# A change to a kernel

A Trainium2 kernel in Tile for eight cores. Each change is traced through the code before it is run; then its result is given, and at the end why.

## The kernel

This version passes the check below.

~~~python
import concourse.bass as bass
import concourse.tile as tile
from concourse import mybir
F32 = mybir.dt.float32
BF = mybir.dt.bfloat16
ALU = mybir.AluOpType
AF = mybir.ActivationFunctionType
AX = mybir.AxisListType
ET = mybir.EngineType
ALLC = ("core_a", "core_b", "hbm")
GROUPS = [list(range(8))]
NB = 2
S = 2048
SCALE = 1.0 / (32.0 ** 0.5)
C6 = (1.0 / 6.0) * (1.0 + 2.0 ** -22)
def input_shard_spec():
    return {
        "x": (ALLC, None, None),
        "ctx_1024": (ALLC, None, None),
        "L0_ffn_w_gate": (ALLC, None),
        "L0_ffn_w_up": (ALLC, None),
        "L0_ffn_w_down": (ALLC, None),
    }
def kernel(tc, ins, outs):
    nc = tc.nc
    out = outs[0]
    V, A, P, T, SY = nc.vector, nc.scalar, nc.gpsimd, nc.tensor, nc.sync
    from contextlib import ExitStack
    with ExitStack() as st:
        sb = st.enter_context(tc.sbuf_pool(name="sb", bufs=1))
        sb2 = st.enter_context(tc.sbuf_pool(name="sb2", bufs=2))
        sbc = st.enter_context(tc.sbuf_pool(name="sbc", bufs=8))
        ps_o = st.enter_context(tc.psum_pool(name="ps_o", bufs=2))
        ps_w = st.enter_context(tc.psum_pool(name="ps_w", bufs=2))
        att = ExitStack()
        ps_s = att.enter_context(tc.psum_pool(name="ps_s", bufs=1))
        sb3 = att.enter_context(tc.sbuf_pool(name="sb3", bufs=2))
        sb4 = att.enter_context(tc.sbuf_pool(name="sb4", bufs=1))
        tp = [None, None]
        ms = st.enter_context(tc.manual_schedule(engines={ET.PE, ET.Activation, ET.DVE, ET.Pool}))
        ident = sb.tile([128, 128], BF, name="ident")
        P.memset(ident[:], 1.0)
        P.affine_select(out=ident[:], in_=ident[:], compare_op=ALU.is_equal, fill=0.0, base=0,
                        pattern=[[-1, 128]], channel_multiplier=1)
        mhalf = sb.tile([128, 2], F32, name="mhalf")
        P.memset(mhalf[:], -0.5)
        nmask = sb.tile([128, 128], BF, name="nmask")
        P.memset(nmask[:], 0.0)
        P.affine_select(out=nmask[:], in_=nmask[:], compare_op=ALU.is_ge, fill=-1e30, base=0,
                        pattern=[[1, 128]], channel_multiplier=-1)
        VVt = [sb4.tile([128, 4, 16, 33], BF, name=f"VV{i}") for i in range(2)]
        for t in VVt:
            P.memset(t[:, :, :, 32:33], 1.0)
        xs = sb.tile([128, NB, 512], BF, name="xs")
        ctx_raw = []
        def load_ctx(n, split=1):
            src = ins["ctx_1024"][n // 4, :, :].rearrange("(p n) h -> p n h", n=16)
            t = sbc.tile([128, 4, 512], BF, name="ctxraw")
            w = 4 // split
            c = n % 4
            for i in range(split):
                SY.dma_start(out=t[:, i * w:(i + 1) * w, :], in_=src[:, c * 4 + i * w:c * 4 + (i + 1) * w, :])
            ctx_raw.append(t)
        def load_w(key, rr=None):
            t = sb.tile([128, 4, 512], BF, name=dict(L0_attn_wo="w_L0_xattn_wq").get(key, "w_" + key))
            ap = ins[key]
            flat = ap.rearrange(rr) if rr else ap
            SY.dma_start(out=t[:], in_=flat.rearrange("(k p) n -> p k n", p=128))
            return t
        load_ctx(0, 2)
        xsrc = ins["x"][:, :, :].rearrange("b p h -> p b h")
        A.dma_start(out=xs[:, 0, :], in_=xsrc[:, 0, :])
        rowsA = sb.tile([8, 128], BF, name="rowsA")
        rowsB = sb.tile([36, 128], BF, name="rowsB")
        r0 = 0
        OFF = {}
        for key, nr in [("L0_xattn_bk", 4), ("L0_xattn_bq", 4), ("L0_xattn_bv", 4), ("L0_attn_ln1_scale", 4),
                        ("L0_attn_ln1_bias", 4), ("L0_attn_ln2_scale", 4), ("L0_attn_ln2_bias", 4), ("L0_attn_b1", 16)]:
            OFF[key] = r0
            r0 += nr
        def load_row(eng, key, nr):
            o = OFF[key]
            dst = rowsA[o:o + nr, :] if o < 8 else rowsB[o - 8:o - 8 + nr, :]
            eng.dma_start(out=dst, in_=ins[key][:].rearrange("(g p) -> g p", p=128))
        load_row(A, "L0_xattn_bk", 4)
        load_row(A, "L0_xattn_bq", 4)
        A.dma_start(out=xs[:, 1, :], in_=xsrc[:, 1, :])
        wk = load_w("L0_xattn_wk")
        wq = load_w("L0_xattn_wq")
        wv = load_w("L0_xattn_wv")
        for n in range(1, 4):
            load_ctx(n)
        for key, nr in [("L0_xattn_bv", 4), ("L0_attn_ln1_scale", 4), ("L0_attn_ln1_bias", 4), ("L0_attn_ln2_scale", 4),
                        ("L0_attn_ln2_bias", 4), ("L0_attn_b1", 16)]:
            load_row(SY, key, nr)
        wsh = sb.tile([128, 4096], BF, name="gat")
        gsh = wsh[0:88, 0:1024].rearrange("p (j h) -> p j h", j=2)
        ush = wsh[0:88, 1024:2048].rearrange("p (j h) -> p j h", j=2)
        dsh = wsh[0:64, 2048:3456]
        SY.dma_start(out=gsh, in_=ins["L0_ffn_w_gate"][:, :].rearrange("(p j) h -> p j h", j=2))
        SY.dma_start(out=ush, in_=ins["L0_ffn_w_up"][:, :].rearrange("(p j) h -> p j h", j=2))
        SY.dma_start(out=dsh, in_=ins["L0_ffn_w_down"][:, :])
        load_ctx(4)
        load_ctx(5)
        wo = load_w("L0_xattn_wo")
        bo_b = sb.tile([128, 512], BF, name="bo_b")
        SY.dma_start(out=bo_b[:], in_=ins["L0_xattn_bo"][:].unsqueeze(0).broadcast_to([128, 512]))
        b2_b = sb.tile([128, 512], BF, name="b2_b")
        SY.dma_start(out=b2_b[:], in_=ins["L0_attn_b2"][:].unsqueeze(0).broadcast_to([128, 512]))
        aq = load_w("L0_attn_wq", "d h m -> d (h m)")
        ak = load_w("L0_attn_wk", "d h m -> d (h m)")
        av = load_w("L0_attn_wv", "d h m -> d (h m)")
        load_ctx(6)
        load_ctx(7)
        ao = load_w("L0_attn_wo", "h m d -> (h m) d")
        w1, w2 = [], []
        for c in range(4):
            t = sbc.tile([128, 4, 512], BF, name="ctxraw")
            SY.dma_start(out=t[:], in_=ins["L0_attn_w1"][:, c * 512:(c + 1) * 512].rearrange("(k p) n -> p k n", p=128))
            w1.append(t)
        for c in range(4):
            t = sbc.tile([128, 4, 512], BF, name="ctxraw")
            SY.dma_start(out=t[:], in_=ins["L0_attn_w2"][c * 512:(c + 1) * 512, :].rearrange("(k p) n -> p k n", p=128))
            w2.append(t)
        cols = sb.tile([128, 44], F32, name="cols")
        def col(key, i):
            o = OFF[key] + i
            return cols[:, o:o + 1]
        def ln_stats(src, tag):
            st6 = sb2.tile([128, 6], F32, name="st6")
            V.bn_stats(st6[:], src)
            mv = sb2.tile([128, 2], F32, name="mv")
            V.bn_aggr(mv[:], st6[:])
            return mv
        def rstd_of(mv, specs, tag):
            n = len(specs)
            ve = sb2.tile([128, n], F32, name="ve")
            for i, (m, a) in enumerate(specs):
                V.tensor_scalar(out=ve[:, i:i + 1], in0=mv[:, 1:2], scalar1=m, scalar2=a, op0=ALU.mult, op1=ALU.add)
            r = sb2.tile([128, n], F32, name="rstd")
            P.tensor_tensor(out=r[:], in0=ve[:], in1=mhalf[:, 0:n], op=ALU.pow)
            return r
        def quant_scale(src, npart, n, b=0):
            nb = n // 16
            s3 = src.rearrange("p (b k) -> p b k", k=16)
            am = sb2.tile([npart, nb], F32, name=f"q_am{b}")
            V.tensor_reduce(out=am[:], in_=s3, axis=AX.X, op=ALU.max, apply_absolute_value=True)
            sc = sb2.tile([npart, nb], F32, name=f"q_sc{b}")
            V.tensor_scalar(out=sc[:], in0=am[:], scalar1=C6, scalar2=1e-12, op0=ALU.mult, op1=ALU.max)
            inv = sb2.tile([npart, nb], F32, name=f"q_inv{b}")
            V.reciprocal(inv[:], sc[:])
            bc = lambda t: t[:].unsqueeze(2).broadcast_to([npart, nb, 16])
            return s3, bc(sc), bc(inv)
        def quant_fin(a, m, sc, dst, E):
            for _ in range(2):
                V.scalar_tensor_tensor(out=a, in0=m, scalar=6291456.0, in1=a, op0=ALU.max, op1=ALU.subtract)
            E.tensor_tensor(out=dst.rearrange("p (b k) -> p b k", k=16), in0=a.rearrange("p (b k) -> p b k", k=16), in1=sc, op=ALU.mult)
        QT, xnTs, xns = [None, None], [None, None], [None, None]
        def q_ln(b):
            mv = ln_stats(xs[:, b, :], "q")
            r = rstd_of(mv, [(1.0, 1e-5)], "q")
            xn = xns[b] = sb2.tile([128, 512], BF, name="xn")
            V.tensor_scalar(out=xn[:], in0=xs[:, b, :], scalar1=mv[:, 0:1], scalar2=r[:, 0:1], op0=ALU.subtract, op1=ALU.mult)
        def q_tr(b):
            p = ps_w.tile([128, 4, 128], BF, name="pw")
            for i in range(4):
                T.transpose(p[:, i, :], xns[b][:, i * 128:(i + 1) * 128], ident[:])
            xnTs[b] = sb2.tile([128, 4, 128], BF, name="xnT")
            V.tensor_copy(xnTs[b][:], p[:])
        def q_mm(b):
            pq = ps_w.tile([128, 4, 128], F32, name="pw")
            for g in range(4):
                for k in range(4):
                    T.matmul(pq[:, g, :], lhsT=wq[:, k, g * 128:(g + 1) * 128], rhs=xnTs[b][:, k, :], start=(k == 0), stop=(k == 3))
            QT[b] = sb.tile([128, 4, 128], BF, name=f"QT{b}")
            for g in range(4):
                V.tensor_scalar(out=QT[b][:, g, :], in0=pq[:, g, :], scalar1=col("L0_xattn_bq", g), scalar2=None, op0=ALU.add)
        KTs, VVs, cTs, Os = {}, {}, {}, [None, None]
        def pT(n, hp):
            def f():
                if hp == 0:
                    cTs[n] = sb3.tile([128, 4, 512], BF, name="ctxT")
                p = ps_w.tile([128, 2, 512], BF, name="pw")
                for hh in range(2):
                    for j in range(4):
                        T.transpose(p[:, hh, j * 128:(j + 1) * 128],
                                    ctx_raw[n][:, j, (hp * 2 + hh) * 128:(hp * 2 + hh + 1) * 128], ident[:])
                V.tensor_copy(cTs[n][:, hp * 2:hp * 2 + 2, :], p[:])
            return f
        def pK(n, g):
            def f():
                if g == 0:
                    KTs[n] = sb3.tile([128, 4, 512], BF, name="KT")
                p = ps_w.tile([128, 512], F32, name="pw")
                for k in range(4):
                    T.matmul(p[:], lhsT=wk[:, k, g * 128:(g + 1) * 128], rhs=cTs[n][:, k, :], start=(k == 0), stop=(k == 3))
                if n == 0 or g == 2:
                    V.tensor_scalar(out=KTs[n][:, g, :], in0=p[:], scalar1=col("L0_xattn_bk", g), scalar2=None, op0=ALU.add)
                else:
                    A.activation(out=KTs[n][:, g, :], in_=p[:], func=AF.Identity, bias=col("L0_xattn_bk", g))
            return f
        def pV(n, j):
            def f():
                VVs[n] = VVt[n % 2]
                p = ps_w.tile([128, 512], F32, name="pw")
                for k in range(4):
                    T.matmul(p[:], lhsT=cTs[n][:, k, j * 128:(j + 1) * 128], rhs=wv[:, k, :], start=(k == 0), stop=(k == 3))
                src = p[:].rearrange("p (h d) -> p h d", d=32)
                V.tensor_copy(VVs[n][:, j, :, 0:32], src)
            return f
        def scores(n, j):
            b = n // 4
            sps = ps_s.tile([128, 4, 512], F32, name="S")
            for g in range(4):
                for r in range(4):
                    T.matmul(sps[:, r, g * 128:(g + 1) * 128], lhsT=KTs[n][32 * r:32 * r + 32, g, j * 128:j * 128 + 128],
                             rhs=QT[b][32 * r:32 * r + 32, g, :], start=True, stop=True)
            pr = sb3.tile([128, 4, 4, 128], BF, name="Pr")
            A.activation(out=pr[:].rearrange("p r g q -> p r (g q)"), in_=sps[:], func=AF.Exp, scale=SCALE)
            return pr
        def pv(n, j, pr):
            b, kt = n // 4, (n % 4) * 4 + j
            if kt == 0:
                Os[b] = [ps_o.tile([128, 512], F32, name="Ob") for _ in range(2)]
            O = Os[b]
            for r in range(4):
                for g in range(4):
                    h = 4 * g + r
                    slot = r * 4 + g
                    o = O[slot // 8][:, (slot % 8) * 33:(slot % 8) * 33 + 33]
                    T.matmul(o, lhsT=pr[:, r, g, :], rhs=VVs[n][:, j, h, :], start=(kt == 0 and slot % 8 == 0), stop=(kt == 15),
                             skip_group_check=True)
        def heads_out(O, dst):
            d5 = dst.rearrange("p (g r d) -> p r g d", g=4, r=4)
            for bk in range(2):
                o4 = O[bk][:, 0:264].rearrange("p (s d) -> p s d", d=33)
                rl = sb2.tile([128, 8], F32, name="rl")
                V.reciprocal(rl[:], o4[:, :, 32])
                for rr in range(2):
                    V.tensor_tensor(out=d5[:, bk * 2 + rr], in0=o4[:, rr * 4:rr * 4 + 4, 0:32],
                                    in1=rl[:, rr * 4:rr * 4 + 4].unsqueeze(2).broadcast_to([128, 4, 32]), op=ALU.mult)
        wmine = sb.tile([128, 2112], BF, name="wmine")
        wall = sb.tile([128, 8, 2112], BF, name="wall")
        def ffn_weights():
            qa = sb.tile([88, 1024], F32, name="qa_w")
            qm = sb.tile([88, 1024], F32, name="qm_w")
            jobs = [(wsh[0:88, 0:1024], 88, 1024), (wsh[0:88, 1024:2048], 88, 1024),
                    (wsh[0:64, 2048:2752], 64, 704), (wsh[0:64, 2752:3456], 64, 704)]
            for i, (qd, npt, n) in enumerate(jobs):
                yield
                s3, sc, inv = quant_scale(qd, npt, n)
                a, m = qa[0:npt, 0:n], qm[0:npt, 0:n]
                a3 = a.rearrange("p (b k) -> p b k", k=16)
                P.tensor_tensor(out=a3, in0=s3, in1=inv, op=ALU.mult)
                yield
                yield
                A.activation(out=m, in_=a, func=AF.Abs, scale=4194304.0)
                P.tensor_scalar(out=m, in0=m, scalar1=6291456.0, scalar2=None, op0=ALU.max)
                P.tensor_tensor(out=a, in0=a, in1=m, op=ALU.add)
                P.tensor_tensor(out=a, in0=a, in1=m, op=ALU.subtract)
                P.tensor_tensor(out=qd.rearrange("p (b k) -> p b k", k=16), in0=a3, in1=sc, op=ALU.mult)
            yield
            for i in range(2):
                qd = wsh[0:88, i * 1024:(i + 1) * 1024]
                dst = wmine[:, i * 704:(i + 1) * 704].rearrange("p (k c j) -> p j k c", k=4, j=2)
                for j in range(2):
                    p = ps_w.tile([128, 4, 88], BF, name="pw")
                    for k in range(4):
                        T.transpose(p[:, k, :], qd[:, j * 512 + k * 128:j * 512 + (k + 1) * 128], ident[0:88, 0:88])
                    V.tensor_copy(dst[:, j], p[:])
                    yield
            yield
            yield
            dst = wmine[:, 1408:2112].rearrange("p (i d) -> p i d", d=64)
            p = ps_w.tile([128, 11, 64], BF, name="pw")
            for i in range(11):
                T.transpose(p[:, i, :], dsh[:, i * 128:(i + 1) * 128], ident[0:64, 0:64])
            V.tensor_copy(dst, p[:])
            yield
            with tc.collective(replica_groups=GROUPS, shared_outs=[wall[:]], sems=1) as cc:
                (recv,) = cc.sems
                inc = cc.remote_dma_broadcast_einops(wall[:], wmine[:], remote_sem=recv, repeat="R p f -> S p R f")
                cc.wait_inc(recv, inc, acquire=[wall[:]])
        outs_sb = sb.tile([128, NB, 512], BF, name="outs_sb")
        sbt2 = [None, None]
        ps_t = [None]
        late = [False]
        ffnA = {}
        def tail(b):
            sbt = tp[b]
            cnt = [0]
            def wt(sh, dt=F32):
                cnt[0] += 1
                if b == 0:
                    return ps_w.tile(sh, dt, name="pw")
                if cnt[0] % (4 if late[0] else 3) == 1:
                    return ps_o.tile(sh, dt, name="Ob")
                if late[0] and cnt[0] % 4 == 3:
                    return ps_w.tile(sh, dt, name="pw")
                return ps_t[0].tile(sh, dt, name="pt")
            def warm(n):
                if b == 1:
                    p = wt([128, 512])
                    for _ in range(n):
                        T.matmul(p[:], lhsT=ident[:], rhs=wo[:, 0, :], start=True, stop=True)
            def tr4(src, n=4):
                p = wt([128, n, 128], BF)
                for i in range(n):
                    T.transpose(p[:, i, :], src[:, i * 128:(i + 1) * 128], ident[:])
                return p
            def affine4(dst, p, s, o):
                for k in range(4):
                    if k < 2:
                        V.tensor_scalar(out=dst[:, k, :], in0=p[:, k, :], scalar1=col(s, k), scalar2=col(o, k), op0=ALU.mult, op1=ALU.add)
                    else:
                        A.activation(out=dst[:, k, :], in_=p[:, k, :], func=AF.Identity, scale=col(s, k), bias=col(o, k))
            def halves(dst, p):
                V.tensor_copy(dst[:, 0:2], p[:, 0:2])
                A.copy(dst[:, 2:4], p[:, 2:4])
            xb = sbt.tile([128, 512], F32, name="xb")
            P.tensor_tensor(out=xb[:], in0=xs[:, b, :], in1=bo_b[:], op=ALU.add)
            va = sbt.tile([128, 16, 33], BF, name="va")
            P.memset(va[:, :, 32:33], 1.0)
            ao_ = sbt.tile([128, 512], BF, name="ao_")
            heads_out(Os[b], ao_[:])
            warm(5)
            if b == 1:
                dm = sb2.tile([128, 1], F32, name="dm")
                A.activation(out=dm[:], in_=cols[:, 0:1], func=AF.Gelu_apprx_tanh)
            yield
            p = tr4(ao_[:])
            aoT = sbt.tile([128, 4, 128], BF, name="aoT")
            for k in range(4):
                if k < 2:
                    V.tensor_scalar(out=aoT[:, k, :], in0=p[:, k, :], scalar1=col("L0_xattn_bv", k), scalar2=None, op0=ALU.add)
                else:
                    A.activation(out=aoT[:, k, :], in_=p[:, k, :], func=AF.Identity, bias=col("L0_xattn_bv", k))
            yield
            pw = wt([128, 512])
            for k in range(4):
                T.matmul(pw[:], lhsT=aoT[:, k, :], rhs=wo[:, k, :], start=(k == 0), stop=(k == 3))
            warm(10)
            x1 = sbt.tile([128, 512], F32, name="x1")
            V.tensor_tensor(out=x1[:], in0=pw[:], in1=xb[:], op=ALU.add)
            mv = ln_stats(x1[:], "l1")
            r = rstd_of(mv, [(1.0, 1e-5), (1.0 + 1e-6, 1e-11)], "l1")
            yield
            z = sbt.tile([128, 512], BF, name="z")
            V.tensor_scalar(out=z[:], in0=x1[:], scalar1=mv[:, 0:1], scalar2=r[:, 1:2], op0=ALU.subtract, op1=ALU.mult)
            y0 = sbt.tile([128, 512], F32, name="y0")
            P.tensor_scalar(out=y0[:], in0=x1[:], scalar1=mv[:, 0:1], scalar2=r[:, 0:1], op0=ALU.subtract, op1=ALU.mult)
            base = sbt.tile([128, 512], F32, name="xb")
            P.tensor_tensor(out=base[:], in0=x1[:], in1=b2_b[:], op=ALU.add)
            yield
            p = tr4(z[:])
            zT = sbt.tile([128, 4, 128], BF, name="zT")
            affine4(zT, p, "L0_attn_ln1_scale", "L0_attn_ln1_bias")
            yield
            qk = []
            for w, nm in ((aq, "fq"), (ak, "fk")):
                pq = wt([128, 4, 128])
                for g in range(4):
                    for k in range(4):
                        T.matmul(pq[:, g, :], lhsT=w[:, k, g * 128:(g + 1) * 128], rhs=zT[:, k, :], start=(k == 0), stop=(k == 3))
                f = sbt.tile([128, 4, 128], BF, name=nm)
                V.tensor_scalar(out=f[:], in0=pq[:], scalar1=0.0, scalar2=0.001, op0=ALU.max, op1=ALU.add)
                qk.append(f)
            yield
            fq, fk = qk
            pv_ = wt([128, 512])
            for k in range(4):
                T.matmul(pv_[:], lhsT=zT[:, k, :], rhs=av[:, k, :], start=(k == 0), stop=(k == 3))
            A.copy(va[:, :, 0:32], pv_[:].rearrange("p (h d) -> p h d", d=32))
            yield
            am = sbt.tile([128, 4, 4, 128], BF, name="am")
            for rr in range(4):
                bank = wt([128, 512])
                T.matmul(bank[:].rearrange("p (g q) -> p g q", g=4), lhsT=ident[:], rhs=nmask[:].unsqueeze(1).broadcast_to([128, 4, 128]),
                         start=True, stop=False, skip_group_check=True)
                for g in range(4):
                    T.matmul(bank[:, g * 128:(g + 1) * 128], lhsT=fk[32 * rr:32 * rr + 32, g, :],
                             rhs=fq[32 * rr:32 * rr + 32, g, :], start=False, stop=True, skip_group_check=True)
                dst = am[:, rr].rearrange("p g q -> p (g q)")
                if rr % 2 == 0:
                    V.tensor_scalar(out=dst, in0=bank[:], scalar1=0.0, scalar2=None, op0=ALU.max)
                else:
                    A.activation(out=dst, in_=bank[:], func=AF.Relu)
                if rr % 2:
                    yield
            O = [wt([128, 512]) for _ in range(2)]
            for rr in range(4):
                for g in range(4):
                    slot = rr * 4 + g
                    T.matmul(O[slot // 8][:, (slot % 8) * 33:(slot % 8) * 33 + 33], lhsT=am[:, rr, g, :], rhs=va[:, 4 * g + rr, :],
                             start=True, stop=True, skip_group_check=True)
            at = sbt.tile([128, 512], BF, name="ao_")
            heads_out(O, at[:])
            warm(4)
            yield
            p = tr4(at[:])
            atT = sbt.tile([128, 4, 128], BF, name="aoT")
            halves(atT, p)
            yield
            pw = wt([128, 512])
            for k in range(4):
                T.matmul(pw[:], lhsT=atT[:, k, :], rhs=ao[:, k, :], start=(k == 0), stop=(k == 3))
            warm(10)
            xa = sbt.tile([128, 512], F32, name="xa")
            V.tensor_tensor(out=xa[:], in0=pw[:], in1=y0[:], op=ALU.add)
            mv = ln_stats(xa[:], "l2")
            r = rstd_of(mv, [(1.0, 1e-6)], "l2")
            P.tensor_tensor(out=base[:], in0=base[:], in1=xa[:], op=ALU.add)
            yield
            y = sbt.tile([128, 512], BF, name="z")
            V.tensor_scalar(out=y[:], in0=xa[:], scalar1=mv[:, 0:1], scalar2=r[:, 0:1], op0=ALU.subtract, op1=ALU.mult)
            yield
            p = tr4(y[:])
            yT = sbt.tile([128, 4, 128], BF, name="zT")
            affine4(yT, p, "L0_attn_ln2_scale", "L0_attn_ln2_bias")
            warm(2)
            yield
            u = sbt.tile([128, 16, 128], BF, name="u")
            o1 = OFF["L0_attn_b1"]
            for mq in range(4):
                pm = wt([128, 4, 128])
                for mi in range(4):
                    for k in range(4):
                        T.matmul(pm[:, mi, :], lhsT=w1[mq][:, k, mi * 128:(mi + 1) * 128], rhs=yT[:, k, :], start=(k == 0), stop=(k == 3))
                V.tensor_tensor(out=u[:, mq * 4:mq * 4 + 4, :], in0=pm[:],
                                in1=cols[:, o1 + mq * 4:o1 + mq * 4 + 4].unsqueeze(2).broadcast_to([128, 4, 128]), op=ALU.add)
                if b == 1:
                    A.activation(out=u[:, mq * 4:mq * 4 + 4, :], in_=u[:, mq * 4:mq * 4 + 4, :], func=AF.Gelu_apprx_tanh)
                yield
            if b == 0:
                A.activation(out=u[:], in_=u[:], func=AF.Gelu_apprx_tanh)
                yield
            pw = wt([128, 512])
            for m in range(16):
                T.matmul(pw[:], lhsT=u[:, m, :], rhs=w2[m // 4][:, m % 4, :], start=(m == 0), stop=(m == 15))
                if m == 7:
                    yield
            if b == 1:
                dm = sb2.tile([128, 1], F32, name="dm")
                A.activation(out=dm[:], in_=cols[:, 0:1], func=AF.Silu)
            warm(20)
            x2 = sbt.tile([128, 512], F32, name="x1")
            V.tensor_tensor(out=x2[:], in0=pw[:], in1=base[:], op=ALU.add)
            mv = ln_stats(x2[:], "l3")
            r = rstd_of(mv, [(1.0, 1e-5)], "l3")
            yield
            x3 = sbt.tile([128, 512], F32, name="xb")
            V.tensor_scalar(out=x3[:], in0=x2[:], scalar1=mv[:, 0:1], scalar2=r[:, 0:1], op0=ALU.subtract, op1=ALU.mult)
            xq = sbt.tile([128, 512], BF, name="z")
            qa = sbt.tile([128, 512], F32, name="xa")
            s3, sc, inv = quant_scale(x3[:], 128, 512, b)
            yield
            V.tensor_tensor(out=qa[:].rearrange("p (b k) -> p b k", k=16), in0=s3, in1=inv, op=ALU.mult)
            A.activation(out=x3[:], in_=qa[:], func=AF.Abs, scale=4194304.0)
            yield
            quant_fin(qa[:], x3[:], sc, xq[:], V)
            yield
            p = tr4(xq[:])
            xqT = sbt.tile([128, 4, 128], BF, name="zT")
            halves(xqT, p)
            yield
            hq = sbt.tile([128, 1408], BF, name="hq")
            hqT = sbt.tile([128, 11, 128], BF, name="hqT")
            hs = {}
            def gu_mm(rp):
                pg, pu = wt([128, 352]), wt([128, 352])
                for p, o in ((pg, 0), (pu, 704)):
                    for k in range(4):
                        T.matmul(p[:].rearrange("p (a c) -> p a c", a=2), lhsT=xqT[:, k, :],
                                 rhs=wall[:, 2 * rp:2 * rp + 2, o + k * 176:o + (k + 1) * 176], start=(k == 0), stop=(k == 3))
                return pg, pu
            def gu_s(rp, pg, pu):
                th = sbt2[b].tile([128, 352], F32, name="th")
                if b == 0:
                    A.activation(out=th[:], in_=pg[:], func=AF.Tanh, scale=0.5)
                else:
                    A.activation(out=th[:], in_=pg[:], func=AF.Silu)
                hs[rp] = (th, pg, pu)
            def gu_a(rp):
                th, pg, pu = hs[rp]
                h = sbt2[b].tile([128, 352], F32, name="h")
                if b == 0:
                    V.scalar_tensor_tensor(out=h[:], in0=th[:], scalar=1.0, in1=pg[:], op0=ALU.add, op1=ALU.mult)
                    V.scalar_tensor_tensor(out=h[:], in0=h[:], scalar=0.5, in1=pu[:], op0=ALU.mult, op1=ALU.mult)
                else:
                    V.tensor_tensor(out=h[:], in0=th[:], in1=pu[:], op=ALU.mult)
                s3, sc, inv = quant_scale(h[:], 128, 352, b)
                a = th[:]
                P.tensor_tensor(out=a.rearrange("p (b k) -> p b k", k=16), in0=s3, in1=inv, op=ALU.mult)
                hs[rp] = (a, h[:], sc)
            def gu_c(rp):
                a, m, sc = hs[rp]
                A.activation(out=m, in_=a, func=AF.Abs, scale=4194304.0)
            def gu_b(rp):
                a, m, sc = hs[rp]
                quant_fin(a, m, sc, hq[:, rp * 352:(rp + 1) * 352], P if b == 1 and rp < 3 else V)
            def gu_t(rp):
                done, new = rp * 352 // 128, (rp + 1) * 352 // 128
                p = tr4(hq[:, done * 128:new * 128], new - done)
                A.copy(hqT[:, done:new, :], p[:])
            def down(rp, pw):
                for i in range(rp * 352 // 128, (rp + 1) * 352 // 128):
                    T.matmul(pw[:], lhsT=hqT[:, i, :], rhs=wall[:, :, 1408 + i * 64:1408 + (i + 1) * 64], start=(i == 0), stop=(i == 10))
            def fin(pw):
                V.tensor_tensor(out=outs_sb[:, b, :], in0=pw[:], in1=x2[:], op=ALU.add)
            if b == 0:
                ffnA.update(mm=gu_mm, s=gu_s, a=gu_a, c=gu_c, b=gu_b, t=gu_t, down=down, fin=fin, wt=wt)
                yield "ffn"
                return
            for rp in range(4):
                gu_s(rp, *gu_mm(rp))
            gu_a(0)
            gu_c(0)
            for rp in range(4):
                if rp < 3:
                    gu_a(rp + 1)
                    gu_c(rp + 1)
                gu_b(rp)
                if rp > 0:
                    gu_t(rp - 1)
                if rp == 1:
                    pw = wt([128, 512])
                if rp > 1:
                    down(rp - 2, pw)
            gu_t(3)
            down(2, pw)
            down(3, pw)
            fin(pw)
        def gather_out(b):
            gat = sb.tile([128, 8, 512], BF, name="gat")
            with tc.collective(replica_groups=GROUPS, shared_outs=[gat[:]], sems=1) as cc:
                (recv,) = cc.sems
                inc = cc.remote_dma_broadcast_einops(gat[:], outs_sb[:, b, :], remote_sem=recv, repeat="R p f -> S p R f")
                cc.wait_inc(recv, inc, acquire=[gat[:]])
            SY.dma_start(out=out[:, :, :].rearrange("(r b) p h -> b p r h", b=NB)[b], in_=gat[:])
        def load_cols(rt, n, o):
            pt = ps_w.tile([128, n], BF, name="pw")
            T.transpose(pt[:], rt[:], ident[0:n, 0:n])
            V.tensor_copy(cols[:, o:o + n], pt[:])
        def warm0(n):
            p = ps_w.tile([128, 128], F32, name="pw")
            for _ in range(n):
                T.matmul(p[:], lhsT=ident[:], rhs=ident[:], start=True, stop=True)
        warm0(32)
        q_ln(0)
        pT(0, 0)()
        pT(0, 1)()
        load_cols(rowsA, 8, 0)
        q_tr(0)
        q_ln(1)
        warm0(8)
        for g in range(4):
            pK(0, g)()
        q_mm(0)
        fw = ffn_weights()
        tA = None
        def ta(m=1):
            for _ in range(m):
                if tA is not None:
                    next(tA, None)
        for n in range(7):
            nk = [[], [0], [1], [2, 3]]
            for j in range(4):
                pr = scores(n, j)
                pV(n, j)()
                if j == 0:
                    pT(n + 1, 0)()
                    pT(n + 1, 1)()
                ta()
                for g in nk[j]:
                    pK(n + 1, g)()
                if n == 6:
                    pV(7, j)()
                if n < 4:
                    next(fw, None)
                if n == 1 and j == 0:
                    load_cols(rowsB, 36, 8)
                if n == 2 and j == 0:
                    q_tr(1)
                if n == 2 and j == 1:
                    q_mm(1)
                pv(n, j, pr)
                ta()
            if n == 3:
                for _ in fw:
                    pass
                tp[0] = st.enter_context(tc.sbuf_pool(name="tpA", bufs=1, side="right"))
                sbt2[0] = st.enter_context(tc.sbuf_pool(name="tpA2", bufs=2, side="right"))
                tA = tail(0)
                next(tA)
        print("left", sum(1 for _ in tA))
        F = ffnA
        for j in range(4):
            pr = scores(7, j)
            if j > 0:
                F["c"](j - 1)
            F["s"](j, *F["mm"](j))
            if j > 0:
                F["b"](j - 1)
            F["a"](j)
            if j > 1:
                F["t"](j - 2)
            pv(7, j, pr)
        att.close()
        tp[1] = st.enter_context(tc.sbuf_pool(name="tpB", bufs=1, reuse_waits="tile"))
        sbt2[1] = st.enter_context(tc.sbuf_pool(name="tpB2", bufs=4, reuse_waits="tile"))
        ps_t[0] = st.enter_context(tc.psum_pool(name="ps_t", bufs=4, reuse_waits="tile"))
        tB = tail(1)
        F["c"](3)
        next(tB)
        F["t"](2)
        next(tB)
        next(tB)
        F["b"](3)
        next(tB)
        next(tB)
        F["t"](3)
        pwA = F["wt"]([128, 512])
        for rp in range(4):
            F["down"](rp, pwA)
        next(tB)
        F["fin"](pwA)
        gather_out(0)
        late[0] = True
        for _ in tB:
            pass
        gather_out(1)
~~~

## The check

Each version is built for the chip and then run in the instruction-level simulator with its race detector on. The run must end, and the outputs must be finite and agree with the reference within bounds. A version can fail by a data race, a semaphore race, a deadlock, NaN or inf, wrong values, a read of memory that it has not written, or a refusal by the build. The simulator fills memory that was never written with NaN and refuses most reads of bytes that still belong to an earlier tile. Tile gives a tile its slot at its first write; tiles of one tag take their slots in the order in which the code first writes them, while other ready work may be reordered; a deadlock over slots is found when the kernel is built. The race detector takes semaphore waits and drains, with what follows from them, as order. Queue order serves between TensorE's matmuls and transposes, except in the row-tile case below; on another engine it does not order a compute instruction's write after an earlier compute instruction's read, whatever the distance. It also counts as data races, when nothing orders them, two engines on one PSUM bank and 32-partition quadrant, reads included; two matmuls from different row tiles of one tiling mode into one bank and quadrant; and two Pool instructions in which different Q7 cores both read or both write the same 16 partitions, the cores being counted from each operand's start partition. A wait on an engine's compute instruction covers its earlier compute instructions. Most reads of SBUF or PSUM bytes last written under another tensor's name are refused, padding included.

## Change 1, to the kernel above

~~~diff
--- before.py
+++ after.py
@@ -1,6 +1,8 @@
 import concourse.bass as bass
 import concourse.tile as tile
 from concourse import mybir
+from concourse.libnrt import PhysicalAddress
+from concourse.replica_groups import get_dma_mask_from_physical, logical_to_physical_core_id
 F32 = mybir.dt.float32
 BF = mybir.dt.bfloat16
 ALU = mybir.AluOpType
@@ -537,6 +539,21 @@
                 inc = cc.remote_dma_broadcast_einops(gat[:], outs_sb[:, b, :], remote_sem=recv, repeat="R p f -> S p R f")
                 cc.wait_inc(recv, inc, acquire=[gat[:]])
             SY.dma_start(out=out[:, :, :].rearrange("(r b) p h -> b p r h", b=NB)[b], in_=gat[:])
+        def send_out(b):
+            gat = sb.tile([128, 8, 512], BF, name="gat")
+            with tc.collective(replica_groups=GROUPS, shared_outs=[gat[:]], sems=1) as cc:
+                (recv,) = cc.sems
+                for arm in tc.SwitchCoreId([ET.Pool]):
+                    rank = arm.logical % 8
+                    phys = logical_to_physical_core_id(arm.logical - rank, arm.node_id_4)
+                    pa = PhysicalAddress.from_phys(phys, node_id=arm.node_id_4)
+                    cc.remote_dma(gat[:, rank, :], outs_sb[:, b, :], remote_sem=recv, pid=pa.pnc, routing_id=pa.rid,
+                                  dma_engine_mask=get_dma_mask_from_physical(int(arm) % 128, phys))
+                    if rank == 0:
+                        total = sum(bin(get_dma_mask_from_physical(
+                            logical_to_physical_core_id(arm.logical + r, arm.node_id_4), phys)).count("1") for r in range(8))
+                        cc.wait_inc(recv, total, acquire=[gat[:]])
+            SY.dma_start(out=out[:, :, :].rearrange("(r b) p h -> b p r h", b=NB)[b], in_=gat[:])
         def load_cols(rt, n, o):
             pt = ps_w.tile([128, n], BF, name="pw")
             T.transpose(pt[:], rt[:], ident[0:n, 0:n])
@@ -628,4 +645,4 @@
         late[0] = True
         for _ in tB:
             pass
-        gather_out(1)
+        send_out(1)
~~~

### Trace

1. The diff, hunk by hunk.
 - Imports: `PhysicalAddress`, `get_dma_mask_from_physical` and `logical_to_physical_core_id`. No buffer is touched.
 - New helper `send_out(b)`: a `gat` tile `[128, 8, 512]` BF in pool `sb` (bufs=1, tag `gat`), one collective semaphore `recv`, a switch over core ids on Pool, one `cc.remote_dma` per arm, one `cc.wait_inc` in the arms with `rank == 0`, then the same output DMA on SP.
 - Last line: `gather_out(1)` becomes `send_out(1)`. The first gather stays a broadcast.

2. Space and tag. The `gat` tag already has `wsh` (`[128, 4096]` BF, 8192 bytes per partition) and the `gat` of `gather_out(0)`, `[128, 8, 512]` BF = 8 * 512 * 2 = 8192 bytes. The new tile is 8192 bytes in the same single slot. No space is added, and no PSUM is touched.

3. Who shares that slot, in time order? First `wsh`, whose last readers are the transposes in `ffn_weights`. Then `gat` of batch 0, filled by all eight senders and read by the SP output DMA. Then `gat` of batch 1. In the old code each core's third tenant was filled over all 8 `R` positions by the broadcast `"R p f -> S p R f"`. In the new code the filler is `cc.remote_dma(gat[:, rank, :], outs_sb[:, b, :], ...)`.

4. Target of the remote DMA. `rank = arm.logical % 8`; `phys = logical_to_physical_core_id(arm.logical - rank, ...)`.
 - logical 0: rank 0, target logical 0, writes `gat[:, 0, :]`.
 - logical 3: rank 3, target logical 0, writes `gat[:, 3, :]` of core 0.
 - logical 7: rank 7, target logical 0, writes `gat[:, 7, :]` of core 0.
 All eight slices land on core 0, 128 * 512 elements each. Source and destination shapes agree. Cores 1 to 7 are the target of no transfer.

5. Does core 0 wait for the right count? `total` sums the bits of `get_dma_mask_from_physical(sender, phys)` for r = 0..7, with `phys` being core 0 when rank is 0. Each sender passes the mask of `int(arm) % 128` and the same `phys`. The sum matches if `int(arm) % 128` is the sender's physical id, which the names suggest but no printed line defines. A semaphore per collective is used with one waiter, and only core 0's `recv` is raised. On core 0, then, the output DMA follows a wait on all eight slices, given `acquire=[gat[:]]`.

6. Could a sender write core 0's `gat` while core 0's SP DMA still reads batch 0 from the same slot? The tile is declared in `shared_outs=[gat[:]]`, the same form as in the gather, and Tile traces tile releases. The peers' ready signalling belongs to `tc.collective`, whose body is not printed. No line of the change drops the declaration. This gives no finding.

7. Operands. `outs_sb[:, b, :]` is SBUF, written by `fin(pw)` inside `tail(1)`: `V.tensor_tensor(out=outs_sb[:, b, :], ...)`, exhausted by `for _ in tB: pass` before the call. Source dtype and destination dtype are both BF, so no cast. The DMA comes from Pool's switch. No crossbar transpose is in the kernel, so the hang of transposes beside remote writes does not apply.

8. Is the switch or the one-sided wait a deadlock? Cores 1 to 7 issue their sends and call no `wait_inc` in their arms; core 0 waits for eight senders, each of which issues its send whatever its rank. Nothing on the senders depends on core 0 beyond the ready exchange of the collective. No cycle shows.

9. What do cores 1 to 7 do after the switch? The line `SY.dma_start(out=out[:, :, :].rearrange("(r b) p h -> b p r h", b=NB)[b], in_=gat[:])` stands outside the switch and outside `if rank == 0`. It runs on every core and reads all 8 * 512 elements of `gat` on 128 partitions. Who wrote those bytes under this tile's name on core 3, say? The remote DMA of core 3 wrote core 0's memory. No peer wrote core 3, as step 4 shows. `cc.wait_inc` with `acquire` ran only in the rank-0 arm.

10. What then lies in the slot on core 3? The second tenant, `gat` of `gather_out(0)`, filled the identical 8192 bytes per partition. So the bytes are finite batch-0 results, but they were last written under the earlier tile. The check refuses most reads of bytes last written under another tensor's name, and most reads of bytes still belonging to an earlier tile. The SP DMA on cores 1 to 7 is such a read.

11. Could that read be excused? `gat` is declared in `shared_outs=[gat[:]]`, so a build refusal for an unwritten tile is not implied. At run time, however, the bytes on cores 1 to 7 are untouched. Were ownership handed over merely by `shared_outs`, the odd batches of `out` on those cores would hold batch-0 data. That would be wrong values if all cores' outputs are compared, and harmless only if core 0's copy alone is judged. The printed lines do not show which cores' outputs are compared.

12. Correction to step 5's scope: the ordering found there holds for core 0 alone. On cores 1 to 7 the SP read has no arriving data to wait for, so it is not a race with a writer but a read with no writer at all. It happens on every schedule.

13. Weighing. The space, shapes, masks and wait count close or rest on unprinted builder code. The certain fault is the unconditional full read of `gat` on seven cores that nobody fills, in a slot last written by the first gather's tile. The refusal is met at that DMA, before any comparison of values; wrong values rank second, and a pass needs both the ownership tracking to let it through and only core 0's output to count. The forecast is a refused read of another tile's data.

Verdict before the run: it reads memory that it has not written, or goes out of bounds (chance of passing: 22 in 100).

### Result

The version read memory that it had not written, or went out of bounds.

~~~text
concourse.bass_interp.WorkerFailure: Worker process crashed during simulation: 2 (exit code 1), 3 (exit code 1), 4 (exit code 1), 5 (exit code 1), 6 (exit code 1), 7 (exit code 1), 8 (exit code 1)
Worker 2 raised RuntimeError: Attempt to read data for sbuf tensor gat_3100 (id: 252) accessed memory that's potentially conflicting with
- gat_2693 (line 536, id: 203)
(The other workers' errors are in this exception's `raised`, and on stderr.)
~~~

## Trying a fix

Steps 9 and 10 found it: worker 2's gat_3100 is the tile in send_out, and gat_2693 (id 203, line 536) is the first gather's tile in the slot. Workers 2 to 8 are the seven cores no sender fills. The output DMA must run only where rank is 0.

~~~diff
--- before.py
+++ after.py
@@ -554,5 +554,7 @@
                             logical_to_physical_core_id(arm.logical + r, arm.node_id_4), phys)).count("1") for r in range(8))
                         cc.wait_inc(recv, total, acquire=[gat[:]])
-            SY.dma_start(out=out[:, :, :].rearrange("(r b) p h -> b p r h", b=NB)[b], in_=gat[:])
+            for arm in tc.SwitchCoreId([ET.Pool]):
+                if arm.logical % 8 == 0:
+                    P.dma_start(out=out[:, :, :].rearrange("(r b) p h -> b p r h", b=NB)[b], in_=gat[:])
         def load_cols(rt, n, o):
             pt = ps_w.tile([128, n], BF, name="pw")
~~~

Only the filled core now reads gat, after the join and the full count; Pool issues the DMA because the switch covers Pool alone. No space or transfer is added. The risks are arms left empty in the second switch and a comparison that includes the other seven cores, whose odd batches of out stay unwritten. The change itself implies that one core's output counts, so a pass is somewhat likelier than not. Chance of passing: 62 in 100.

The patched version passed the check.

The pass confirms that confining the output DMA to the core that receives the slices removes the refused read; the patched version was not run on a chip. It cures the fault and keeps the one-target sends. It gives up batch-1 rows of `out` on the other seven cores, which nothing writes now. Moving the DMA from SP to Pool follows the switch's engine list; no run tested that choice alone. `gather_out` needs no mending, since its broadcast fills every core.

## Why change 1 failed

The check's rule decides: most reads of SBUF or PSUM bytes last written under another tensor's name are refused, and this output DMA's read is one of them. Before the change the broadcast filled every core's `gat` under the new tile's name before that core's output DMA read it, so reusing the single slot was harmless. On a chip the failing version would store stale batch-0 results for batch 1 on seven cores; whether anything uses those copies is not printed.

The trace in hindsight. Steps 4, 9 and 10 decided it and hold. One remark in step 5 needs a limit: only core 0's `recv` is raised by transfers, but the join pads the count on the other cores as well, so their output DMA runs instead of hanging. Step 5 also rested on an undefined `int(arm) % 128`, and step 6 on the unprinted body of `tc.collective`; the patched version passes with both lines unchanged, so neither gave a fault in the check. Step 11's doubt, whether `shared_outs` hands over ownership, is settled: the read was refused. Its other doubt leans towards rank 0's output alone being judged, since the patched version passes although nothing writes the batch-1 rows of `out` on the other seven cores.

To carry over. When an all-core broadcast is replaced by sends to one core, check each later read that still runs on every core: on the cores no longer targeted, find who writes those bytes under that tile's name.
